# A change to a kernel

A Trainium2 kernel in raw Bass. Each change is traced through the code before it is run; then its result is given, and at the end why.

## The inputs

The reference program's inputs, by name, type and shape:

~~~text
L0_attn_x: float32 [4, 256, 256]
L0_attn_Wq: float32 [256, 256]
L0_attn_bq: float32 [256]
L0_attn_Wk: float32 [256, 256]
L0_attn_bk: float32 [256]
L0_attn_Wv: float32 [256, 256]
L0_attn_bv: float32 [256]
L0_attn_Wo: float32 [256, 256]
L0_attn_bo: float32 [256]
L0_ffn_router_weight: float32 [64, 256]
L0_ffn_gate_up_proj: float32 [64, 256, 192]
L0_ffn_down_proj: float32 [64, 96, 256]
L0_c: float32 [4, 256]
L0_wmod: float32 [256, 1536]
~~~

## The kernel

This version passes the check below. Parts that the changes do not touch are left out, as marked.

~~~python
import concourse.bass as bass
from concourse import mybir
from contextlib import ExitStack
def adaln_moe_program(nc, x, wqkvT, bias, woT, routerT, gate_up, down, cond, wmod,
                      rope, consts, token_ids, out):
    FP32, BF16, FP16 = mybir.dt.float32, mybir.dt.bfloat16, mybir.dt.float16
    I32, U32 = mybir.dt.int32, mybir.dt.uint32
    ACT, ALU, AX = mybir.ActivationFunctionType, mybir.AluOpType, mybir.AxisListType
    B, S, H = x.shape
    P = 128
    TPB = S // P
    HC = H // P
    NH = 16
    D = H // NH
    E, _, GU = gate_up.shape
    I = GU // 2
    K = 8
    CAP = 128
    TOK = B * S
    SLOTS = E * CAP
    ROW = H + 4
    NACC = 4
    ACCROWS = TOK + CAP
    EW = HC * (GU + 1) + H
    EARLY = 32
    GRP = 8
    SCALE = 1.0 / float(D) ** 0.5
    EPS = 1e-5
    FAR = -3.0e38
# ... lines 30 to 36 stand in the diff
            return ctx.enter_context(nc.sbuf_tensor(name, shape, dt))
        def sem(name):
            return ctx.enter_context(nc.semaphore(name))
        arena = sb("arena", [P, E * EW])
        x_sb = sb("x_sb", [P, B * TPB, H])
        gbB = sb("gbB", [P, B, H])
        rows = sb("rows", [P, TPB, ROW])
        cst = sb("cst", [P, 4 * P + NH + E])
        ident = cst[:, 0:P]
        tok = sb("tok", [P, B * TPB + 1], I32)
        router_sb = sb("router_sb", [P, HC, E])
        zero_row = sb("zero_row", [P, ROW])
        expert_w = arena[:, :].rearrange("p (e w) -> p e w", w=EW)
        NXE = 8
        stage = sb("stage", [P, NXE * (ROW + 5) + 2 * HC * CAP + 6 * I + 2 * CAP + NACC * H])
# ... lines 52 to 77 left out
        SC = TPB * S - P
        scratch = region(arena, EARLY * EW, E * EW)
        probT = scratch([2, 4 * SC])
        v_aug = scratch([TPB, NH, 32])
        qT = scratch([NH // 2, S], FP16)
        h1T = scratch([HC, S])
        xn = scratch([TPB, H])
        rope1 = scratch([TPB, 2 * H])
        rope2 = scratch([2 * H])
        q_split = scratch([TPB, NH, 4, D], FP16)
        k_split = scratch([TPB, NH, 4, D], FP16)
        att_sb = scratch([2, 512])
        att_tok = scratch([TPB, H])
# ... lines 91 to 101 stand in the diff
        before = region(arena, at, at + NH * S // 4)
        bias_p = before([3, P], BF16, parts=4 * H // P)
        at += NH * S // 4 + HC * S + TPB * H + (TPB + 1) * 2 * H + TPB * NH * 4 * D
        before = region(arena, at, at + 8 * H)
        bias_f = before([2, P], parts=4 * H // P)
        early = region(stage, 0, stage.shape[1])
        rope_sb = sb("rope_sb", [P, TPB, 2, D])
        kz = sb("kz", [P, NH, S], FP16)
# ... lines 110 to 116 left out
        onesb = sb("onesb", [P, P], BF16)[:, :]
        pickb = early([NH, P], BF16)
        ones3 = early([P], BF16, parts=3)
# ... lines 120 to 125 stand in the diff
        dump = h2T
        rs1 = sb("rs1", [P, 4, B * TPB])
        mv2 = sb("mv2", [P, TPB, 2])
        rs2 = sb("rs2", [P, 4, TPB])
        rmax = sb("rmax", [P, TPB, NH])
        negr = early([TPB, NH])
        neg2 = early([TPB, P // NH, NH], BF16)
        negT = early([S], BF16)
        rden = sb("rden", [P, TPB, NH])
        logit = early([TPB, E])
        logit_rep = early([TPB, E])
        top8 = sb("top8", [P, TPB, K])
        exp8 = sb("exp8", [P, TPB, K])
        sum8 = sb("sum8", [P, TPB])
# ... lines 140 to 144 left out
        bank = [ctx.enter_context(nc.psum_tensor(f"bank{i}", [P, 512], FP32)) for i in range(8)]
# ... lines 146 to 157 left out
        s_mb = sem("mod_broadcast")
# ... lines 159 to 172 left out
        a_mod = sem("mod_rows_copied")
# ... lines 174 to 193 left out
        p_s1 = sem("scores_for_max")
        v_max = sem("max_taken")
        v_neg = sem("neg_max_split")
        p_negT = sem("neg_max_T")
        a_negT = sem("neg_max_T_ready")
        p_s2 = sem("scoresT_in_bank")
        a_exp = sem("probs_ready")
        p_pv = sem("pv_done")
# ... lines 202 to 204 left out
        p_attT = sem("attT_in_bank")
        a_attT = sem("attT_ready")
# ... lines 207 to 213 stand in the diff
        v_top = sem("top8_ready")
        a_sum = sem("sum8_ready")
# ... lines 216 to 221 left out
        g_free = sem("rows_free")
# ... lines 223 to 246 left out
        ALL = range(TPB)
        chunks = [(g, 0, 4, 0) for g in range(4)] + [(g, i0, 2, 1) for g in range(4) for i0 in (0, 2)]
        def back_bank(what, alt):
# ... lines 250 to 255 stand in the diff
        block = ctx.enter_context(nc.Block())
        def linker(eng, chain):
            n = [0]
            def link(ins):
                n[0] += 1
                ins.then_inc(chain, 1)
                eng.wait_ge(chain, n[0])
# ... lines 263 to 267 left out
        def _(sp):
            wm = wmod.rearrange("(k p) n -> p k n", p=P)
            xr = x.rearrange("b (t p) h -> p (b t) h", p=P)
            sp.dma_start(x_sb[:, 0:TPB, :], xr[:, 0:TPB, :]).then_inc(s_x0, 16)
            sp.dma_start(condT[:, 0, :, :], cond).then_inc(s_ct, 16)
            sp.dma_start(wmod_sb[:, :, 0:2 * H], wm[:, :, 0:2 * H]).then_inc(s_m0, 16)
            sp.dma_start(bias_f[:, 0, :], bias).then_inc(s_bias, 16)
            sp.dma_start(cst[:, :], consts).then_inc(s_c, 16)
            sp.dma_start(wqkv_sb, wqkvT.rearrange("(k p) n -> p k n", p=P)).then_inc(s_w, 16)
            sp.dma_start(rope_sb[:, :, :, :], rope.rearrange("(t p) a d -> p t a d", p=P)).then_inc(s_rt, 16)
            sp.dma_start(tok[:, :], token_ids).then_inc(s_rt, 16)
            sp.dma_start(x_sb[:, TPB:, :], xr[:, TPB:, :]).then_inc(s_x, 16)
            sp.wait_ge(g_bias, 1)
# ... lines 281 to 283 left out
            sp.dma_start(wmod_sb[:, :, 2 * H:], wm[:, :, 2 * H:]).then_inc(s_m, 16)
            sp.dma_start(wo_sb, woT.rearrange("(k p) n -> p k n", p=P)).then_inc(s_w2, 16)
            sp.dma_start(router_sb[:, :, :], routerT.rearrange("(k p) n -> p k n", p=P)).then_inc(s_w2, 16)
            def load_experts(e0, n, s):
                some = bass.ds(e0, n)
                for k in range(HC):
                    sp.dma_start(expert_w[:, some, k * (GU + 1):k * (GU + 1) + GU],
                                 gate_up[some, k * P:(k + 1) * P, :].rearrange("e p f -> p e f")).then_inc(s, 16)
                sp.dma_start(expert_w[0:I, some, HC * (GU + 1):EW],
                             down[some, :, :].rearrange("e i h -> i e h")).then_inc(s, 16)
            sp.wait_ge(s_zero, 1)
            def fill_slots(n):
                sp.dma_start(slot_rows[n * 1024:(n + 1) * 1024, :].rearrange("(e c) r -> c e r", c=CAP),
                             zero_row[:, None, :].broadcast_to([P, 8, ROW])).then_inc(s_fill, 16)
            for n in range(2):
                fill_slots(n)
# ... lines 300 to 306 stand in the diff
            for a in range(NACC):
                sp.dma_start(sums[a].rearrange("(n p) h -> p n h", p=P),
                             zero_row[:, None, 0:H].broadcast_to([P, ACCROWS // P, H])).then_inc(s_fill, 16)
            for e0 in range(0, EARLY, GRP):
                load_experts(e0, GRP, s_ew)
            sp.wait_ge(v_slot, B * TPB)
            load_experts(EARLY, GRP, s_lw[0])
            sp.wait_ge(g_scat, 16 * K * B * TPB)
            def load_slots(i, j, first):
                e = GRP * i + j
                if not first:
                    sp.wait_ge(v_meta, e - GRP + 1)
                    sp.wait_ge(p_xeT, e - GRP + 1)
                sp.dma_start(xe[:, j, :], slot_rows.rearrange("(e c) r -> c e r", c=CAP)[:, e, :]).then_inc(xe_ld[j], 16)
# ... lines 321 to 332 left out
            for a in range(NACC):
                sp.wait_ge(added[a], 16 * adds_before(E, a))
# ... lines 335 to 338 left out
            for b in range(B):
                sp.wait_ge(v_out, b + 1)
                sp.dma_start(out[b].rearrange("(t p) h -> p t h", p=P), x_sb[:, bass.ts(b, TPB), :]).then_inc(s_out, 16)
            sp.wait_ge(s_out, 16 * B)
        @block.gpsimd
        def _(pool):
# ... lines 345 to 355 left out
            def fresh_rows(b):
                nc.gpsimd.memset(rows[:, :, H + 3:H + 4], 0.0)
                nc.gpsimd.tensor_copy(rows[:, :, H + 2:H + 3].bitcast(I32),
                                      tok[:, TPB * b:TPB * (b + 1)].rearrange("p (t o) -> p t o", o=1)).then_inc(g_free, 1)
# ... lines 360 to 367 left out
            nc.gpsimd.tensor_copy(identb, ident)
# ... lines 369 to 371 left out
            nc.gpsimd.tensor_copy(pickb[:, :, :], cst[:, 4 * P:4 * P + NH, None].broadcast_to([P, NH, P])).then_inc(g_csts, 1)
# ... lines 373 to 377 left out
                                          router_sb[:, k, e0:e1].rearrange("p (e o) -> p e o", o=1)).then_inc(g_rcol, 1)
            router_columns(0, EARLY)
# ... lines 380 to 399 stand in the diff
                if n == 1:
                    pool.wait_ge(p_s2, 12 * c + 7)
                elif n == 2:
                    pool.wait_ge(p_s2, 12 * c + 10)
                elif n == 3:
                    pool.wait_ge(p_s2, 12 * c + 12)
                elif n == 4:
                    pool.wait_ge(p_pv, 4 * c + 4)
                elif n == 5:
                    pool.wait_ge(p_attq, TPB * c + TPB)
                elif n == 6:
                    pool.wait_ge(p_s1, 12 * it + 2)
                elif n == 7:
                    pool.wait_ge(p_o, it)
                elif n == 8:
                    pool.wait_ge(p_s1, 12 * it + 5)
                elif n == 9:
                    pool.wait_ge(v_x2, it)
                elif n == 10:
                    pool.wait_ge(v_max, 12 * it + 4)
                elif n == 11:
                    pool.wait_ge(p_s1, 12 * it + 6)
                elif n == 12:
                    pool.wait_ge(v_max, 12 * it + 6)
                elif n == 13:
                    pool.wait_ge(p_log, it)
                elif n == 14:
                    pool.wait_ge(v_sel, it)
                elif n == 15:
                    pool.wait_ge(v_max, 12 * it + 10)
            def scatter(b):
# ... lines 431 to 436 stand in the diff
                    pool.wait_ge(g_sent, b + 1)
# ... lines 438 to 443 stand in the diff
                            beside(b, K * t + k)
                        elif b == B - 2:
                            beside_last_attention(K * t + k)
                        pool.indirect_dma_start(
                            slot_rows, bass.IndirectOffsetOnAxis(ap=idx[:, t, k:k + 1], axis=0),
                            src[:, t, :], None, bounds_check=SLOTS - 1, oob_is_err=False).then_inc(g_scat, 16)
# ... lines 450 to 455 left out
            def add_expert(e):
# ... lines 457 to 460 left out
                pool.indirect_dma_start(
                    sums[a], bass.IndirectOffsetOnAxis(ap=meta[:, j, 2:3].bitcast(U32), axis=0),
                    ye[:, j % NACC, :], None, bounds_check=ACCROWS - 1, oob_is_err=True,
                    compute_op=ALU.add).then_inc(added[a], 16)
# ... lines 465 to 467 left out
        def _(act):
            link, clear = linker(act, ach)
            act.wait_ge(s_ct, 16)
            nc.scalar.activation(condT[:, 1, :, :], condT[:, 0, :, :], ACT.Tanh, scale=0.5).then_inc(a_tanh, 1)
# ... lines 472 to 478 left out
            def front(it):
                act.wait_ge(p_xnT, it + 1)
                for k in range(HC):
                    nc.scalar.activation(h1T[:, k, :], bank[3][:, k * S:(k + 1) * S], ACT.Identity,
                                         bias=modT[:, k, bass.ts(it, 1)], scale=modT[:, 2 + k, bass.ts(it, 1)]).then_inc(a_h1T, 1)
            def high(it, t):
                act.wait_ge(v_rope, TPB * it + t + 1)
                nc.scalar.activation(q_split[:, t, :, 0:2, :], rope_part(t, 0), ACT.Copy).then_inc(a_hi, 1)
                nc.scalar.activation(k_split[:, t, :, 0::2, :], rope_part(t, 1), ACT.Copy).then_inc(a_hi, 1)
            def softmax(b, it):
                n = 0
                for g in range(4):
                    if g >= 2:
                        act.wait_ge(p_pv, 4 * b + g - 1)
                    for part in range(3):
                        act.wait_ge(p_s2, 12 * b + n + 1)
                        dst = probT[:, g % 2, part * 512:(part + 1) * 512]
                        nc.scalar.activation(dst, bank[4 + n % 3][:, :], ACT.Exp, scale=SCALE).then_inc(a_exp, 1)
# ... lines 497 to 499 left out
                    if g >= 2:
                        half = g - 2
                        act.wait_ge(p_pv, 4 * b + 2 * half + 2)
                        nc.scalar.activation(att_sb[:, half, :], bank[7][:, :], ACT.Copy).then_inc(a_att, 1)
            def v_copy(it):
                act.wait_ge(p_v, TPB * (it + 1))
                nc.scalar.activation(v_aug[:, :, :, 0:D], bank[3][:, :].rearrange("p (t h d) -> p t h d", t=TPB, h=NH),
                                     ACT.Copy).then_inc(a_vaug, 1)
            def k_copy(it, t):
                act.wait_ge(p_qkT, 4 * it + 2 * t + 2)
                src = bank16[(0, 3)[t]].rearrange("p (g q) -> p g q", q=P)
                for half in range(2):
                    r = slice(64 * half, 64 * half + 64)
                    nc.scalar.activation(kz[r, half::2, t * P:(t + 1) * P], src[r, :, :], ACT.Copy).then_inc(a_kT, 1)
            def att_copy(ts, n, alt):
                act.wait_ge(p_attT, n)
                q = slice(ts[0] * P, (ts[-1] + 1) * P)
                nc.scalar.activation(attT[:, :, q], back_bank("attT", alt)[:, :].rearrange("p (k q) -> p k q", k=HC)[:, :, q],
                                     ACT.Copy).then_inc(a_attT, 1)
# ... lines 519 to 529 stand in the diff
                    nc.scalar.activation(exp8[:, t, :], top8[:, t, :], ACT.Exp, bias=rows[:, t, H:H + 1],
                                         accum_out=sum8[:, t:t + 1]).then_inc(a_sum, 1)
            def negs(it):
                act.wait_ge(p_negT, it + 1)
                nc.scalar.activation(negT, bankb[0][:, 0:S], ACT.Copy).then_inc(a_negT, 1)
            def statistics(n0, n1):
                for n in range(n0, n1):
                    link(nc.scalar.activation(dump[:, n % TPB, :], x_sb[:, n, :], ACT.Identity, scale=1.0 / H,
                                              accum_out=mv1[:, n, 0:1]))
                link(nc.scalar.activation(neg_mean[:, n0:n1], mv1[:, n0:n1, 0], ACT.Copy, scale=-1.0 / float(H) ** 0.5))
                for n in range(n0, n1):
                    last = nc.scalar.activation(dump[:, n % TPB, :], x_sb[:, n, :], ACT.Square, scale=1.0 / float(H) ** 0.5,
                                                bias=neg_mean[:, n:n + 1], accum_out=mv1[:, n, 1:2])
# ... lines 543 to 553 left out
            v_copy(0)
            k_copy(0, 0)
            k_copy(0, 1)
# ... lines 557 to 563 stand in the diff
            def one_round(it, more):
                softmax(it - 1, it)
                v_copy(it)
                k_copy(it, 0)
                att_copy(ALL, it, 0)
                k_copy(it, 1)
# ... lines 570 to 576 stand in the diff
                clear()
                one_round(it, True)
            clear()
            one_round(B - 1, False)
            softmax(B - 1, None)
# ... lines 582 to 591 stand in the diff
                s = GRP * i + j
                if not last:
# ... lines 594 to 596 left out
                    nc.scalar.activation(xeT[:, j % 2, :], bank[j % 2][:, 0:HC * CAP], ACT.Copy).then_inc(a_xeT, 1)
                if not (first and j < 1) and not (last and j > 0):
# ... lines 599 to 603 left out
                    nc.scalar.activation(tanhg[:, q % 2, :], bank[2 + q % 2][:, 0:I], ACT.Tanh, scale=0.5).then_inc(a_tg, 1)
                    if not first:
                        act.wait_ge(v_ye, s - GRP + (j == 0))
                    nc.scalar.activation(gatew[:, q:q + 1], bank[2 + q % 2][:, GU:GU + 1], ACT.Exp,
                                         bias=meta[:, q, 0:1]).then_inc(a_w, 1)
                if not (first and j < 2) and not (last and j > 1):
# ... lines 610 to 613 left out
                    nc.scalar.activation(hidT[:, q % 2, :], bank[4 + q % 2][0:I, 0:CAP], ACT.Copy).then_inc(a_hidT, 1)
# ... lines 615 to 622 left out
        def _(pe):
            mm = nc.tensor.matmul
            def keep_warm(n, idle=bank[0]):
                for _ in range(n):
                    mm(idle[:, :], onesb, onesb[:, None, :].broadcast_to([P, 4, P]), start=True, stop=True)
# ... lines 628 to 631 left out
            for n in range(4):
                for k in range(HC):
                    last = mm(bank[4][:, n * B:(n + 1) * B], wmod_sb[:, k, n * P:(n + 1) * P], condT[:, 3, k, :],
# ... lines 635 to 637 left out
            def mod_columns(n0, n1):
                pe.wait_ge(s_m, 16)
                for n in range(n0, n1):
                    c = (n - 4 + HC) % (4 * HC)
                    for k in range(HC):
                        last = mm(bank[7][:, c * B:(c + 1) * B], wmod_sb[:, k, n * P:(n + 1) * P], condT[:, 3, k, :],
                                  start=k == 0, stop=k == HC - 1)
# ... lines 645 to 651 stand in the diff
                    pe.wait_ge(a_kT, 2 * TPB * it)
                pe.wait_ge(v_xn, it + 1)
                for t in range(TPB):
                    for k in range(HC):
                        last = nc.tensor.transpose(bank[3][:, k * S + t * P:k * S + (t + 1) * P],
                                                   xn[:, t, k * P:(k + 1) * P], ident)
                last.then_inc(p_xnT, 1)
            def qkv(it, t, what=(0, 1)):
                pe.wait_ge(a_h1T, HC * (it + 1))
                for n in what:
                    dst, c0, c1 = ((bank[1 + t][:, :], 0, 2 * H), (bank[3][:, t * H:(t + 1) * H], 2 * H, 3 * H))[n]
                    for k in range(HC):
                        mm(dst, h1T[:, k, t * P:(t + 1) * P], wqkv_sb[:, k, c0:c1], start=k == 0, stop=False)
                    if isinstance(it, int) and it == 0 and t == 0:
# ... lines 666 to 676 left out
            def scores_for_max(it, n0, n1, b):
                for n in range(n0, n1):
                    g, i0, nh, qt = chunks[n]
                    if n in (0, 4):
                        pe.wait_ge(v_qT, TPB * it + qt + 1)
                        pe.wait_ge(a_kT, 2 * (TPB * it + qt + 1))
                    heads = groups[g][i0:i0 + nh]
                    bk = bank[4 + n % 3]
                    if n >= 3:
                        pe.wait_ge(v_max, 12 * it + n - 2)
                    w = (qt + 1) * P
                    view = bk[:, 0:len(heads) * w].rearrange("p (h k) -> p h k", k=w)
                    mm(view[:, :, w - P:w], identb, maskb[:, None, :].broadcast_to([P, len(heads), P]),
                       start=True, stop=False, skip_group_check=True)
                    for i, h in enumerate(heads):
                        last = mm(view[:, i, :], qT[:, h // 2, qt * P:(qt + 1) * P], kz[:, h, 0:w],
                                  start=False, stop=i == len(heads) - 1, skip_group_check=True)
# ... lines 694 to 699 stand in the diff
                last.then_inc(p_negT, 1)
            def attend(b):
                pe.wait_ge(a_negT, b + 1)
                n = 0
                def pv(g):
# ... lines 705 to 709 left out
                    for kt in range(TPB):
                        for i, h in enumerate(groups[g]):
                            c = (g % 2) * S
                            src = (probT[:, g % 2, i * S:(i + 1) * S] if kt == 0 else
                                   probT[:, g % 2, 4 * S + i * P:4 * S + (i + 1) * P])
                            last = mm(bank[7][32 * i:32 * i + 32, c + kt * P:c + S], v_aug[:, kt, h, :], src,
                                      start=kt == 0, stop=kt == TPB - 1, skip_group_check=True)
                    last.then_inc(p_pv, 1)
                for g in range(4):
                    for heads, kt in ((groups[g][0:2], 0), (groups[g][2:4], 0), (groups[g], 1)):
# ... lines 720 to 731 left out
                        last.then_inc(p_s2, 1)
# ... lines 733 to 736 left out
            def att_transposes(b):
                pe.wait_ge(a_att, 2 * b + 2)
                for t in range(TPB):
                    for g in range(4):
                        last = nc.tensor.transpose(bank[4 + t][:, g * P:(g + 1) * P],
                                                   att_sb[:, g // 2, (g % 2) * S + t * P:(g % 2) * S + (t + 1) * P], ident)
                    last.then_inc(p_attq, 1)
            def out_transposes(b, ts, alt):
                for t in ts:
                    pe.wait_ge(v_att, TPB * b + t + 1)
                    for k in range(HC):
                        last = nc.tensor.transpose(back_bank("attT", alt)[:, k * S + t * P:k * S + (t + 1) * P],
                                                   att_tok[:, t, k * P:(k + 1) * P], ident)
                last.then_inc(p_attT, 1)
            def o_proj(ts, n, alt):
                pe.wait_ge(a_attT, n)
                for t in ts:
                    dst = back_bank("o", alt)[:, t * H:(t + 1) * H]
                    for k in range(HC):
# ... lines 756 to 770 stand in the diff
                                  router_sb[:, k, :], start=k == 0, stop=k == HC - 1)
                last.then_inc(p_log, 1)
            def ranks(ts, n, alt):
                pe.wait_ge(v_sel, n)
                for t in ts:
                    dst = back_bank("router", alt)[:, 256 + t * E:256 + (t + 1) * E]
                    mm(dst, prefixb, sel[:, t, :], start=True, stop=False)
                    last = mm(dst, onesb, seen[:, t, :], start=False, stop=True)
                last.then_inc(p_cum, 1)
            def one_round(it, more):
# ... lines 781 to 785 left out
                out_transposes(b, ALL, 0)
                scores_for_max(it, 0, 2, b)
                o_proj(ALL, it, 0)
# ... lines 789 to 815 stand in the diff
            qkv(0, 0, (0,))
            qkv(0, 1, (0,))
# ... lines 818 to 824 left out
            scores_for_max(0, 0, 3, None)
            front(1)
            scores_for_max(0, 3, 6, None)
            qkv(1, 0, (0,))
            scores_for_max(0, 6, 9, None)
            mod_transpose()
            qkv(1, 0, (1,))
            scores_for_max(0, 9, 12, None)
# ... lines 833 to 837 left out
            pe.wait_ge(a_mod, 1)
# ... lines 839 to 841 left out
            attend(B - 1)
            att_transposes(B - 1)
# ... lines 844 to 854 stand in the diff
            pe.wait_ge(g_rcol, HC)
            pe.wait_ge(s_ew, 16 * 3 * EARLY // GRP)
            def expert_steps(i, j, first, last_):
                s = GRP * i + j
                if not last_:
# ... lines 860 to 862 left out
                    for k in range(HC):
                        last = nc.tensor.transpose(bank[j % 2][:, k * CAP:(k + 1) * CAP], xe[:, j, k * P:(k + 1) * P], ident)
# ... lines 865 to 875 left out
                if not (first and j < 2) and not (last_ and j > 1):
# ... lines 877 to 880 left out
                    nc.tensor.transpose(bank[4 + q % 2][0:I, 0:CAP], hid[:, q % 2, :], ident).then_inc(p_hidT, 1)
# ... lines 882 to 907 left out
        def _(dve):
# ... lines 909 to 913 left out
            V.tensor_scalar(condT[:, 3, :, :], condT[:, 2, :, :], 0.5, None, ALU.mult).then_inc(v_silu, 1)
            def statistics(n0, n1):
# ... lines 916 to 919 left out
                V.tensor_scalar(rs1[:, 0, n0:n1], mv1[:, n0:n1, 1], EPS, None, ALU.add).then_inc(v_var1, 1)
            def refine(rs):
                link(V.scalar_tensor_tensor(rs[:, 1, :], rs[:, 2, :], -0.5, rs[:, 2, :], ALU.mult, ALU.mult))
                link(V.tensor_tensor(rs[:, 1, :], rs[:, 1, :], rs[:, 0, :], ALU.mult))
                link(V.scalar_tensor_tensor(rs[:, 3, :], rs[:, 1, :], 1.5, rs[:, 2, :], ALU.add, ALU.mult))
# ... lines 925 to 927 left out
            refine(rs1[:, :, 0:TPB])
            def modulation_front():
                dve.wait_ge(p_modT, 1)
                modv = bank[4][:, 0:4 * B].rearrange("p (n b) -> p n b", b=B)
                link(V.tensor_copy(modT[:, 0:2, :], modv[:, 0:2, :]))
# ... lines 933 to 942 stand in the diff
                V.scalar_tensor_tensor(g, mod_t[:, 1, :, :], 0.25, mod_t[:, 0, :, :], ALU.max,
                                       ALU.mult).then_inc(v_mod, 1)
            def normalise(it):
                for t in range(TPB):
                    n = TPB * it + t
                    ins = V.tensor_scalar(xn[:, t, :], x_sb[:, n, :], mv1[:, n, 0:1], rs1[:, 3, bass.ts(n, 1)],
                                          ALU.subtract, ALU.mult)
# ... lines 950 to 953 left out
            def rope_tile(it, t):
                dve.wait_ge(p_qkv, TPB * it + t + 1)
                qk = bank[1 + t][:, :]
                pairs = qk.rearrange("p (m i two) -> p m i two", i=D // 2, two=2)
                r2 = rope2.rearrange("p (m i two) -> p m i two", i=D // 2, two=2)
# ... lines 959 to 966 left out
                V.tensor_tensor(rope1[:, t, :], rope1[:, t, :], rope2, ALU.add).then_inc(v_rope, 1)
                dve.wait_ge(v_rope, TPB * it + t + 1)
            def low(it, t):
                dve.wait_ge(a_hi, 2 * (TPB * it + t + 1))
                link(V.tensor_tensor(q_split[:, t, :, 2:4, :], rope_part(t, 0), q_split[:, t, :, 0:2, :], ALU.subtract))
                V.tensor_tensor(k_split[:, t, :, 1::2, :], rope_part(t, 1), k_split[:, t, :, 0::2, :],
                                ALU.subtract).then_inc(v_split, 1)
            def q_copy(it, t):
                dve.wait_ge(p_qkT, 4 * it + 2 * t + 1)
                src = bank16[(1, 2)[t]].rearrange("p (g q) -> p g q", q=P)
                V.tensor_copy(qT[:, :, t * P:(t + 1) * P], src).then_inc(v_qT, 1)
            def maxima(it, n0, n1):
                for n in range(n0, n1):
                    g, i0, nh, qt = chunks[n]
                    par, half = g // 2, g % 2
                    dve.wait_ge(p_s1, 12 * it + n + 1)
                    w = (qt + 1) * P
                    src = bank[4 + n % 3][:, 0:nh * w].rearrange("p (h k) -> p h k", k=w)
                    h0 = par + 8 * half + 2 * i0
                    V.tensor_reduce(rmax[:, qt, h0:h0 + 2 * nh - 1:2], src, AX.X, ALU.max).then_inc(v_max, 1)
            def split_maxima(it):
                dve.wait_ge(v_max, 12 * (it + 1))
                link(V.tensor_scalar(negr[:, :, :], rmax[:, :, :], -1.0, None, ALU.mult))
                link(V.tensor_copy(neg2[:, :, 0, :], negr[:, :, :]))
                V.tensor_tensor(neg2[:, :, 1, :], negr[:, :, :], neg2[:, :, 0, :], ALU.subtract).then_inc(v_neg, 1)
            def attention_out(b):
                for t in range(TPB):
                    dve.wait_ge(p_attq, TPB * b + t + 1)
                    src = bank[4 + t][:, :].rearrange("p (m c) -> p m c", c=32)
                    link(V.reciprocal(rden[:, t, :], src[:, :, D]))
                    dst = att_tok[:, t, :].rearrange("p (m par d) -> p par m d", par=2, d=D)
                    V.tensor_tensor(dst, src[:, :, 0:D].rearrange("p (par m) d -> p par m d", par=2),
                                    rden[:, t, :].rearrange("p (par m o) -> p par m o", par=2, o=1).broadcast_to([P, 2, NH // 2, D]),
                                    ALU.mult).then_inc(v_att, 1)
            def residual(b, ts, n, alt):
                dve.wait_ge(p_o, n)
                dve.wait_ge(s_mb, 32)
# ... lines 1004 to 1028 stand in the diff
                    link(V.max(top8[:, t, :], logit[:, t, :]))
                V.tensor_scalar(rows[:, a, H:H + 1], top8[:, a, 0:1], -1.0, None, ALU.mult).then_inc(v_top, 1)
                for t in ts:
                    link(V.match_replace(logit_rep[:, t, :], top8[:, t, :], logit[:, t, :], FAR))
                last = V.tensor_tensor(sel[:, a, :], logit[:, a, :], logit_rep[:, a, :], ALU.not_equal)
                for t in ts:
                    if t + 1 < TPB:
                        link(last)
                        last = V.tensor_tensor(seen[:, t + 1, :], seen[:, t, :], sel[:, t, :], ALU.add)
                last.then_inc(v_sel, 1)
                dve.wait_ge(v_sel, n)
            def slots(b, ts, n, alt):
                a = tiles(ts)
                dve.wait_ge(p_cum, n)
                rank = back_bank("router", alt)[:, 256:256 + TPB * E].rearrange("p (t e) -> p t e", t=TPB)[:, a, :]
                link(V.scalar_tensor_tensor(code[:, 0, a, :], rank, float(CAP), sel[:, a, :], ALU.is_le, ALU.mult))
                base = cst[:, None, 4 * P + NH:4 * P + NH + E].broadcast_to([P, len(ts), E])
                V.scalar_tensor_tensor(code[:, 1, a, :], rank, -1.0, base, ALU.mult, ALU.add).then_inc(v_rank, 1)
                dve.wait_ge(v_rank, n + 1)
                link(V.tensor_tensor(code[:, 0, a, :], code[:, 0, a, :], code[:, 1, a, :], ALU.mult))
                if len(ts) == TPB:
                    link(V.tensor_tensor(seen[:, 0, :], seen[:, TPB - 1, :], sel[:, TPB - 1, :], ALU.add))
                for t in ts:
                    link(V.max(code8[:, t, :], code[:, 0, t, :]))
                dve.wait_ge(a_sum, TPB * b + ts[-1] + 1)
                link(V.reciprocal(rows[:, a, H + 1], sum8[:, a]))
                for t in ts:
                    V.tensor_scalar(slot_idx[:, t, :], code8[:, t, :], -1.0, float(BIGSLOT), ALU.mult, ALU.add).then_inc(v_slot, 1)
# ... lines 1057 to 1060 left out
            def link(ins):
                chain_count[0] += 1
                plain_link(ins)
# ... lines 1064 to 1072 stand in the diff
            dve.wait_ge(v_rank, 1)
            link(V.memset(neg2[:, :, :, :], 0.0))
# ... lines 1075 to 1084 left out
            refine(rs1[:, :, TPB:2 * TPB])
# ... lines 1086 to 1090 left out
            V.tensor_scalar(rs1[:, 0, 2 * TPB:], mv1[:, 2 * TPB:, 1], EPS, None, ALU.add).then_inc(v_var1, 1)
            maxima(0, 4, 12)
            split_maxima(0)
            dve.wait_ge(a_rs1, 3)
            refine(rs1[:, :, 2 * TPB:])
            def one_round(it, more):
# ... lines 1097 to 1101 left out
                if more:
                    normalise(it + 1)
                q_copy(it, 0)
                attention_out(b)
# ... lines 1106 to 1118 stand in the diff
            clear()
            one_round(B - 1, False)
# ... lines 1121 to 1132 stand in the diff
                if not last_:
                    dve.wait_ge(xe_ld[j], 16 * i + 16)
# ... lines 1135 to 1137 left out
                if not (first and j < 1) and not (last_ and j > 0):
                    q = (j - 1) % GRP
                    gu = bank[2 + q % 2]
# ... lines 1141 to 1143 left out
                    link(V.scalar_tensor_tensor(hid0[:, q % 2, :], tanhg[:, q % 2, :], 1.0, gu[:, 0:I], ALU.add, ALU.mult))
                    V.scalar_tensor_tensor(hid[:, q % 2, :], hid0[:, q % 2, :], 0.5, gu[:, I:GU],
                                           ALU.mult, ALU.mult).then_inc(v_hid, 1)
                if not (first and j < 3):
# ... lines 1148 to 1152 left out
                    V.tensor_scalar(ye[:, q % NACC, :], bank[6 + q % 2][:, 0:H], gatew[:, q:q + 1], meta[:, q, 1:2],
                                    ALU.mult, ALU.mult).then_inc(v_ye, 1)
# ... lines 1155 to 1182 left out
def kernel(**inputs):
# ... lines 1184 to 1188 left out
    B, S, H = a["attn_x"].shape
    D, P, E, CAP = 16, 128, a["ffn_router_weight"].shape[0], 128
# ... lines 1191 to 1228 left out
~~~

## The check

Each version is built for the chip and then run in the instruction-level simulator with its race detector on. The run must end, and the outputs must be finite and agree with the reference within bounds. A version can fail by a data race, a semaphore race, a deadlock, NaN or inf, wrong values, a read of memory that it has not written, or a refusal by the build. The simulator fills memory that was never written with NaN and refuses most reads of bytes that still belong to an earlier tile.

## Change 1, to the kernel above

~~~diff
--- before.py
+++ after.py
@@ -30,7 +30,7 @@
     BIGSLOT = 2 * SLOTS
     slot_rows = nc.dram_tensor("slot_rows", [SLOTS, ROW], FP32, kind="Internal").ap()
     sums = [nc.dram_tensor(f"sum{a}", [ACCROWS, H], FP32, kind="Internal").ap() for a in range(NACC)]
-    mod_dram = nc.dram_tensor("mod_rows", [B, 4 * H], FP32, kind="Internal").ap()
+    mod_dram = nc.dram_tensor("mod_rows", [B, 2 * H], FP32, kind="Internal").ap()
     ctx = ExitStack()
     with ctx:
         def sb(name, shape, dt=FP32):
@@ -91,11 +91,11 @@
         attT = scratch([HC, S])
         wqkv_sb = scratch([HC, 3 * H])
         wo_sb = scratch([HC, H])
-        modB = scratch([B, 3 * H])
+        gaB = scratch([B, H])
         h2T = scratch([HC, S])
-        mod_cols = scratch([B, 4 * HC])
+        gates = scratch([B, 2 * HC])
         mod_t = scratch([2, B, 2 * HC])
-        mod_rows = scratch([P], parts=B * 4 * HC)
+        mod_rows = scratch([P], parts=B * 2 * HC)
         before = region(arena, EARLY * EW, EARLY * EW + 2 * 4 * SC)
         wmod_sb = before([HC, 6 * H])
         at = EARLY * EW + 2 * 4 * SC + TPB * NH * 32
@@ -120,6 +120,7 @@
         bias3 = early([4 * H], BF16, parts=3)
         condT = sb("condT", [P, 4, HC, B])
         modT = sb("modT", [P, 4, B])
+        modT2 = sb("modT2", [P, 4, B])
         stats = sb("stats", [P, B * TPB, 6])
         mv1 = sb("mv1", [P, B * TPB, 2])
         neg_mean = sb("neg_mean", [P, B * TPB])
@@ -207,7 +208,10 @@
         p_o = sem("o_proj_done")
         v_x2 = sem("x2_variance")
         a_rs2 = sem("rstd2_guess")
-        v_h2 = sem("h2_ready")
+        v_nm = sem("rstd2_and_mean_ready")
+        a_xn2 = sem("xn2_ready")
+        p_rows = sem("h2_rows_in_bank")
+        a_rows = sem("h2_rows_ready")
         p_h2T = sem("h2T_in_bank")
         a_h2T = sem("h2T_ready")
         p_log = sem("logits_in_bank")
@@ -250,6 +254,7 @@
             return bank[{"attT": (6, 3), "o": (7, 1), "h2T": (0, 2), "router": (7, 1)}[what][alt]]
         def tiles(ts):
             return slice(ts[0], ts[-1] + 1)
+        r2 = rope2.rearrange("p (t h) -> p t h", t=TPB)
         def rope_part(t, n):
             return (rope1[:, t, n * H:(n + 1) * H].rearrange("p (h o d) -> p h o d", h=NH, o=1)
                     .broadcast_to([P, NH, 2, D]))
@@ -300,7 +305,7 @@
             sp.wait_ge(a_mod, 1)
             sp.dma_start(mod_dram.rearrange("b (n p) -> (b n) p", p=P), mod_rows[:, :]).then_inc(s_md, 16)
             sp.wait_ge(s_md, 16)
-            sp.dma_start(modB, mod_dram[None, :, H:4 * H].broadcast_to([P, B, 3 * H])).then_inc(s_mb, 16)
+            sp.dma_start(gaB, mod_dram[None, :, H:2 * H].broadcast_to([P, B, H])).then_inc(s_mb, 16)
             sp.dma_start(gbB[:, :, :], mod_dram[None, :, 0:H].broadcast_to([P, B, H])).then_inc(s_mb, 16)
             for n in range(2, 8):
                 fill_slots(n)
@@ -380,20 +385,24 @@
             pool.wait_ge(s_fill, 16 * (8 + NACC))
             def beside_last_attention(n):
                 c = B - 1
-                if n in (1, 2, 3, 4):
-                    pool.wait_ge(p_s2, 12 * c + 3 + 2 * n)
-                elif n in (5, 6):
-                    pool.wait_ge(p_pv, 4 * c + n - 2)
-                elif n == 7:
+                if n == 1:
+                    pool.wait_ge(v_neg, B)
+                elif n in (2, 3, 4, 5, 6, 7):
+                    pool.wait_ge(p_s2, 12 * c + 2 * n - 3)
+                elif n in (8, 9):
+                    pool.wait_ge(p_pv, 4 * c + n - 5)
+                elif n == 10:
                     pool.wait_ge(p_attq, TPB * B)
-                elif n == 8:
+                elif n == 11:
                     pool.wait_ge(p_attT, B)
-                elif n == 9:
+                elif n == 12:
                     pool.wait_ge(p_o, B)
-                elif n == 10:
-                    pool.wait_ge(p_attT, B + 1)
-                elif n == 11:
+                elif n == 13:
                     pool.wait_ge(v_x2, B)
+                elif n == 14:
+                    pool.wait_ge(v_nm, B)
+                elif n == 15:
+                    pool.wait_ge(p_h2T, B)
             def beside(b, n):
                 c = b + 1
                 it = b + 2
@@ -431,6 +440,7 @@
                 src, idx = rows, slot_idx
                 pool.wait_ge(g_free, b + 1)
                 if b < B - 1:
+                    pool.wait_ge(a_rows, b + 1)
                     pool.wait_ge(v_slot, TPB * (b + 1))
                     nc.gpsimd.tensor_copy(sent_idx[:, :, :], slot_idx[:, :, :])
                     nc.gpsimd.tensor_copy(sent[:, :, :], rows[:, :, :]).then_inc(g_sent, 1)
@@ -438,6 +448,8 @@
                     fresh_rows(b + 1)
                     src, idx = sent, sent_idx
                 for t in range(TPB):
+                    if b == B - 1:
+                        pool.wait_ge(a_rows, B + t)
                     pool.wait_ge(v_slot, TPB * b + t + 1)
                     for k in range(K):
                         if b < B - 2:
@@ -519,11 +531,23 @@
             def rstd(ts, n):
                 act.wait_ge(v_x2, n)
                 rstd_guess(rs2[:, :, tiles(ts)]).then_inc(a_rs2, 1)
-            def h2_copy(ts, n, alt):
+            def h2_normalise(b, ts, n):
+                act.wait_ge(v_nm, n)
+                for t in ts:
+                    nc.scalar.activation(r2[:, t, :], x_sb[:, TPB * b + t, :], ACT.Identity, bias=rs2[:, 1, t:t + 1],
+                                         scale=rs2[:, 3, t:t + 1]).then_inc(a_xn2, 1)
+            def h2_copy(b, ts, n, alt):
                 act.wait_ge(p_h2T, n)
                 q = slice(ts[0] * P, (ts[-1] + 1) * P)
-                nc.scalar.activation(h2T[:, :, q], back_bank("h2T", alt)[:, :].rearrange("p (k q) -> p k q", k=HC)[:, :, q],
-                                     ACT.Copy).then_inc(a_h2T, 1)
+                for k in range(HC):
+                    src = back_bank("h2T", alt)[:, k * S:(k + 1) * S]
+                    nc.scalar.activation(h2T[:, k, q], src[:, q], ACT.Identity, bias=modT2[:, k, bass.ds(b, 1)],
+                                         scale=modT2[:, HC + k, bass.ds(b, 1)]).then_inc(a_h2T, 1)
+            def rows_copy(b, ts, n, alt):
+                act.wait_ge(p_rows, n)
+                act.wait_ge(g_free, b + 1)
+                src = back_bank("h2T", alt)[:, :].rearrange("p (t h) -> p t h", t=TPB)
+                nc.scalar.activation(rows[:, tiles(ts), 0:H], src[:, tiles(ts), :], ACT.Copy).then_inc(a_rows, 1)
             def exp_sums(ts, n):
                 act.wait_ge(v_top, n)
                 for t in ts:
@@ -557,7 +581,7 @@
             front(1)
             statistics(3 * TPB, B * TPB)
             act.wait_ge(p_modR, 1)
-            nc.scalar.activation(mod_rows[:, :], bank[7][0:B * 4 * HC, P:2 * P], ACT.Copy).then_inc(a_mod, 1)
+            nc.scalar.activation(mod_rows[:, :], bank[7][0:B * 2 * HC, P:2 * P], ACT.Copy).then_inc(a_mod, 1)
             negs(0)
             act.wait_ge(v_var1, 3)
             rstd_guess(rs1[:, :, 2 * TPB:]).then_inc(a_rs1, 1)
@@ -570,7 +594,9 @@
                 if more:
                     front(it + 1)
                 rstd(ALL, it)
-                h2_copy(ALL, it, 0)
+                h2_normalise(it - 1, ALL, it)
+                h2_copy(it - 1, ALL, it, 0)
+                rows_copy(it - 1, ALL, it, 0)
                 exp_sums(ALL, it)
                 negs(it)
             with act.Fori(1, B - 1) as it:
@@ -582,10 +608,14 @@
             for t in ALL:
                 att_copy((t,), B + t, t)
             rstd((0,), B)
-            h2_copy((0,), B, 0)
+            h2_normalise(B - 1, (0,), B)
+            h2_copy(B - 1, (0,), B, 0)
             rstd((1,), B + 1)
+            h2_normalise(B - 1, (1,), B + 1)
+            rows_copy(B - 1, (0,), B, 0)
             exp_sums((0,), B)
-            h2_copy((1,), B + 1, 1)
+            h2_copy(B - 1, (1,), B + 1, 1)
+            rows_copy(B - 1, (1,), B + 1, 1)
             exp_sums((1,), B + 1)
             nc.scalar.preload_act_table_set("exp_and_others")
             def expert_steps(i, j, first, last):
@@ -645,7 +675,7 @@
                 last.then_inc(p_mod, 1)
             def mod_transpose():
                 pe.wait_ge(v_mod, 1)
-                nc.tensor.transpose(bank[7][0:B * 4 * HC, P:2 * P], mod_cols.rearrange("p b n -> p (b n)"),
+                nc.tensor.transpose(bank[7][0:B * 2 * HC, P:2 * P], gates.rearrange("p b n -> p (b n)"),
                                     ident).then_inc(p_modR, 1)
             def front(it):
                 if not isinstance(it, int) or it > 0:
@@ -694,6 +724,8 @@
                     last.then_inc(p_s1, 1)
             def neg_transposes(it):
                 pe.wait_ge(v_neg, it + 1)
+                if not isinstance(it, int) or it > 0:
+                    pe.wait_ge(a_rows, it)
                 for t in range(TPB):
                     last = nc.tensor.transpose(bankb[0][:, t * P:(t + 1) * P],
                                                neg2[:, t, :, :].rearrange("p c h -> p (c h)"), identb)
@@ -756,15 +788,21 @@
                         mm(dst, attT[:, k, t * P:(t + 1) * P], wo_sb[:, k, :], start=k == 0, stop=False)
                     last = mm(dst, ones3, bias3[:, 3 * H:4 * H], start=False, stop=True)
                 last.then_inc(p_o, 1)
-            def h2_transposes(ts, n, alt):
-                pe.wait_ge(v_h2, n)
-                for t in ts:
+            def h2_transposes(b, ts, n, alt):
+                for t in ts:
+                    pe.wait_ge(a_xn2, TPB * b + t + 1)
                     for k in range(HC):
                         last = nc.tensor.transpose(back_bank("h2T", alt)[:, k * S + t * P:k * S + (t + 1) * P],
-                                                   rows[:, t, k * P:(k + 1) * P], ident)
+                                                   r2[:, t, k * P:(k + 1) * P], ident)
                 last.then_inc(p_h2T, 1)
+            def rows_transposes(ts, alt):
+                for t in ts:
+                    for k in range(HC):
+                        last = nc.tensor.transpose(back_bank("h2T", alt)[:, t * H + k * P:t * H + (k + 1) * P],
+                                                   h2T[:, k, t * P:(t + 1) * P], ident)
+                last.then_inc(p_rows, 1)
             def router(ts, n, alt):
-                pe.wait_ge(a_h2T, n)
+                pe.wait_ge(a_h2T, HC * n)
                 for t in ts:
                     for k in range(HC):
                         last = mm(back_bank("router", alt)[:, t * E:(t + 1) * E], h2T[:, k, t * P:(t + 1) * P],
@@ -789,27 +827,26 @@
                 scores_for_max(it, 2, 5, b)
                 if more:
                     front(it + 1)
-                    keep_warm(4)
                     qkv(it + 1, 0)
                 else:
-                    keep_warm(12)
+                    keep_warm(8)
                 scores_for_max(it, 5, 7, b)
-                keep_warm(2)
-                h2_transposes(ALL, it, 0)
-                scores_for_max(it, 7, 8, b)
+                h2_transposes(b, ALL, it, 0)
+                scores_for_max(it, 7, 9, b)
                 router(ALL, it, 0)
-                scores_for_max(it, 8, 11, b)
+                rows_transposes(ALL, 0)
+                scores_for_max(it, 9, 11, b)
                 if more:
                     qkv(it + 1, 1, (0,))
                 else:
-                    keep_warm(6)
+                    keep_warm(4)
                 ranks(ALL, it, 0)
                 scores_for_max(it, 11, 12, b)
                 if more:
                     qkv(it + 1, 1, (1,))
-                keep_warm(4 if more else 8)
+                else:
+                    keep_warm(6)
                 neg_transposes(it)
-                keep_warm(3, bank[4])
             front(0)
             keep_warm(2)
             pe.wait_ge(s_w, 16)
@@ -844,11 +881,16 @@
             for t in ALL:
                 out_transposes(B - 1, (t,), t)
                 o_proj((t,), B + t, t)
-            for t in ALL:
-                keep_warm(4)
-                h2_transposes((t,), B + t, t)
-                router((t,), B + t, t)
-                ranks((t,), B + t, t)
+            keep_warm(4)
+            h2_transposes(B - 1, (0,), B, 0)
+            router((0,), B, 0)
+            rows_transposes((0,), 0)
+            keep_warm(2)
+            h2_transposes(B - 1, (1,), B + 1, 1)
+            ranks((0,), B, 0)
+            router((1,), B + 1, 1)
+            rows_transposes((1,), 1)
+            ranks((1,), B + 1, 1)
             pe.wait_ge(v_slot, TPB * B)
             pe.wait_ge(g_scat, 16 * K * B * TPB)
             keep_warm(7)
@@ -933,10 +975,11 @@
                 V.tensor_scalar(modT[:, 2:4, :], modv[:, 2:4, :], 1.0, None, ALU.add).then_inc(v_modT, 1)
             def modulation_columns():
                 dve.wait_ge(p_mod, 2)
-                link(V.tensor_copy(mod_cols, bank[7][:, 0:B * 4 * HC].rearrange("p (n b) -> p b n", b=B)))
-                cb = mod_cols[:, :, 3 * HC:4 * HC]
-                link(V.tensor_scalar(cb, cb, 1.0, None, ALU.add))
-                g = mod_cols[:, :, 0:2 * HC]
+                cols = bank[7][:, 0:B * 4 * HC].rearrange("p (n b) -> p n b", b=B)
+                link(V.tensor_copy(modT2[:, 0:HC, :], cols[:, 2 * HC:3 * HC, :]))
+                link(V.tensor_scalar(modT2[:, HC:2 * HC, :], cols[:, 3 * HC:4 * HC, :], 1.0, None, ALU.add))
+                g = gates
+                link(V.tensor_copy(g, bank[7][:, 0:B * 2 * HC].rearrange("p (n b) -> p b n", b=B)))
                 link(V.tensor_scalar(mod_t[:, 0, :, :], g, 0.0, 2.0, ALU.is_ge, ALU.mult))
                 link(V.tensor_scalar(mod_t[:, 0, :, :], mod_t[:, 0, :, :], 1.0, None, ALU.subtract))
                 link(V.scalar_tensor_tensor(mod_t[:, 1, :, :], g, -1.0, g, ALU.mult, ALU.max))
@@ -1004,25 +1047,21 @@
                 for_all = tiles(ts)
                 xb = x_sb[:, bass.ds(TPB * b + ts[0], len(ts)), :]
                 link(V.tensor_tensor(r2[:, for_all, :], back_bank("o", alt)[:, :].rearrange("p (t h) -> p t h", t=TPB)[:, for_all, :],
-                                     mrow(b, 0, ts), ALU.mult))
+                                     mrow(b, ts), ALU.mult))
                 link(V.tensor_tensor(xb, xb, r2[:, for_all, :], ALU.add))
                 for t in ts:
                     link(V.bn_stats(stats[:, t, :], x_sb[:, TPB * b + t, :]))
                 for t in ts:
                     link(V.bn_aggr(mv2[:, t, :], stats[:, t, :]))
                 V.tensor_scalar(rs2[:, 0, for_all], mv2[:, for_all, 1], EPS, None, ALU.add).then_inc(v_x2, 1)
-            def hidden_rows(b, ts, n):
+            def finish_rstd(ts, n):
+                a = tiles(ts)
+                dve.wait_ge(a_rs2, n)
+                refine(rs2[:, :, a])
+                V.scalar_tensor_tensor(rs2[:, 1, a], mv2[:, a, 0], -1.0, rs2[:, 3, a], ALU.mult, ALU.mult).then_inc(v_nm, 1)
+            def picks(b, ts, n, alt):
                 a = tiles(ts)
                 dve.wait_ge(g_free, b + 1)
-                dve.wait_ge(a_rs2, n)
-                refine(rs2[:, :, a])
-                for t in ts:
-                    link(V.tensor_scalar(r2[:, t, :], x_sb[:, TPB * b + t, :], mv2[:, t, 0:1], rs2[:, 3, t:t + 1],
-                                         ALU.subtract, ALU.mult))
-                link(V.tensor_tensor(r2[:, a, :], r2[:, a, :], mrow(b, 2, ts), ALU.mult))
-                V.tensor_tensor(rows[:, a, 0:H], r2[:, a, :], mrow(b, 1, ts), ALU.add).then_inc(v_h2, 1)
-            def picks(ts, n, alt):
-                a = tiles(ts)
                 dve.wait_ge(p_log, n)
                 link(V.tensor_copy(logit[:, a, :], back_bank("router", alt)[:, 0:TPB * E].rearrange("p (t e) -> p t e", t=TPB)[:, a, :]))
                 for t in ts:
@@ -1064,9 +1103,8 @@
             def clear():
                 chain_count[0] = 0
                 plain_clear()
-            r2 = rope2.rearrange("p (t h) -> p t h", t=TPB)
-            def mrow(b, n, ts):
-                return modB[:, bass.ts(b, 1), n * H:(n + 1) * H].broadcast_to([P, len(ts), H])
+            def mrow(b, ts):
+                return gaB[:, bass.ts(b, 1), :].broadcast_to([P, len(ts), H])
             normalise(0)
             modulation_front()
             V.memset(seen[:, :, :], 0.0).then_inc(v_rank, 1)
@@ -1106,13 +1144,19 @@
                 q_copy(it, 1)
                 maxima(it, 0, 2)
                 residual(b, ALL, it, 0)
-                maxima(it, 2, 4)
-                hidden_rows(b, ALL, it)
-                maxima(it, 4, 8)
-                picks(ALL, it, 0)
-                maxima(it, 8, 12)
-                split_maxima(it)
-                slots(b, ALL, it, 0)
+                maxima(it, 2, 3)
+                finish_rstd(ALL, it)
+                maxima(it, 3, 9)
+                picks(b, ALL, it, 0)
+                if more:
+                    maxima(it, 9, 12)
+                    split_maxima(it)
+                    slots(b, ALL, it, 0)
+                else:
+                    maxima(it, 9, 10)
+                    slots(b, ALL, it, 0)
+                    maxima(it, 10, 12)
+                    split_maxima(it)
             with dve.Fori(1, B - 1) as it:
                 clear()
                 one_round(it, True)
@@ -1121,12 +1165,12 @@
             clear()
             attention_out(B - 1)
             residual(B - 1, (0,), B, 0)
-            hidden_rows(B - 1, (0,), B)
+            finish_rstd((0,), B)
             residual(B - 1, (1,), B + 1, 1)
-            picks((0,), B, 0)
+            finish_rstd((1,), B + 1)
+            picks(B - 1, (0,), B, 0)
             slots(B - 1, (0,), B, 0)
-            hidden_rows(B - 1, (1,), B + 1)
-            picks((1,), B + 1, 1)
+            picks(B - 1, (1,), B + 1, 1)
             slots(B - 1, (1,), B + 1, 1)
             def expert_steps(i, j, first, last_):
                 s = GRP * i + j
~~~

### Trace

1. Hunks in diff order.
- `mod_dram` becomes `[B, 2*H]`.
- Scratch: `modB`→`gaB [B,H]`, `mod_cols`→`gates [B,2*HC]`, `mod_rows` on `B*2*HC` partitions.
- `modT2 [P,4,B]` is added.
- Semaphores: `v_h2` goes; `v_nm`, `a_xn2`, `p_rows`, `a_rows` come.
- `r2` moves to program level, a view of `rope2`.
- SP loads `gaB` from columns H:2H.
- Pool: `beside_last_attention` is renumbered; `scatter` gains `a_rows` waits.
- ACT: `h2_normalise` writes `r2`; `h2_copy` applies scale and shift per k; `rows_copy` moves bank 0 or 2 to `rows`; the mod_rows copy shrinks; new call order.
- PE: `mod_transpose` shrinks; `neg_transposes` waits `a_rows`; `h2_transposes` reads `r2`; `rows_transposes` is new; the router waits `HC*n`; the `keep_warm` calls move.
- DVE: `modT2` and `gates` are filled; `hidden_rows` gives way to `finish_rstd`; `picks` gets `g_free`; `mrow` shrinks; the order of rounds and of the tail changes.

2. Shapes. `att_sb` and `h2T` as `[HC, S]` in one 512-column bank, with `modT2` holding 4 column groups, imply HC=2, H=256, S=256, TPB=2. `r2` covers 2*H = TPB*H columns, so the view fits `rope2`. `modT2[:, 0:HC]` and `[:, HC:2*HC]` fill all 4 groups.

3. Modulation columns. `c = (n - 4 + HC) % (4 * HC)`. The old rows used H:2H for the first gate, 2H:3H as the addend and 3H:4H (plus one) as the factor. The new code takes `cols[:, 2*HC:3*HC]` as bias and `cols[:, 3*HC:4*HC]` + 1 as scale, and keeps columns 0:2*HC as gates. These match. `gaB` reads H:2H and `gbB` 0:H of the shortened DRAM rows, which is in bounds. Are the `modT2` bytes written before ACT reads them? Both writes are linked before the `v_mod` increment; `mod_transpose` waits `v_mod`, and ACT waits `p_modR` before the rounds. Ordered.

4. `r2` between engines. DVE `residual` writes `r2` and its add reads it under `link`; then `v_x2` rises, ACT `rstd` follows, DVE `finish_rstd` raises `v_nm`, and `h2_normalise` writes `r2` after `act.wait_ge(v_nm, n)`. PE waits `a_xn2 >= TPB*b+t+1`: in round 1, b=0, values 1 and 2; in the tail, 2(B-1)+1 and 2(B-1)+2. ACT adds two per round, then one and one. May the next `rope2` write overtake the transposes? `picks` waits `p_log`, raised by a matmul behind those transposes, and the tensor engine page has matmuls finishing in program order. The top of the round (1097 to 1101) is left out, but it follows that wait on DVE.

5. `finish_rstd` arithmetic. `refine` links its last write of `rs2[:,3]`; then `rs2[:,1] = mean * -1 * rstd`. Identity with scale rstd and bias -mean*rstd gives the normalised row. All operands are SBUF, and bias and scale are `[P,1]`. Legal.

6. Counts. `a_h2T` grows by HC per `h2_copy`, so round it reaches HC*it, and the tail HC*B and HC*(B+1); the router waits `HC * n`. `p_rows` and `a_rows` grow by one: it in the rounds, B and B+1 in the tail. Pool waits `a_rows >= b+1` for b<B-1 and B+t in the tail. Both agree.

7. Deadlock in a round. PE scores 2..4 need `v_max` up to 12*it+2 (DVE maxima 0..1). `h2_transposes` needs `finish_rstd`, which comes after `maxima(it, 2, 3)`, whose scores chunk 2 PE has already issued. Scores 7, 8 need `v_max` up to 12*it+6, within `maxima(it, 3, 9)`. Scores 9, 10 need up to 12*it+8, also there. `ranks` needs `v_sel` after `picks`. With `more` false, `slots` sits after maxima 9 and needs `p_cum`, from a PE instruction that needs no later maxima. No cycle shows. Pool's `v_neg >= B` at n=1 depends on split_maxima of round B-1, which does not wait on that scatter.

8. Bank 0 in a round with `more` true. `h2_transposes(..., 0)` fills bank 0; `h2_copy` reads it; the router's `a_h2T >= HC*it` puts both reads before `rows_transposes(ALL, 0)`, which refills bank 0. `rows_copy` reads it after `p_rows`. The next bank 0 write visible is `neg_transposes` (`bankb[0]`), behind `pe.wait_ge(a_rows, it)`. Between them stand scores (banks 4 to 6), `qkv(it+1, 1, ...)` (banks 2 and 3) and `ranks` (bank 7). This case is covered.

9. Bank 0 when `more` is false, it=B-1. Does the else arm leave bank 0 alone? `def keep_warm(n, idle=bank[0])` runs `mm(idle[:, :], onesb, ..., start=True, stop=True)` over all 512 columns of bank 0. The order on PE is `rows_transposes(ALL, 0)`, `scores_for_max(it, 9, 11, b)`, `keep_warm(4)`. The waits in between are `v_max` 12*it+7 and 12*it+8, raised by DVE within `maxima(it, 3, 9)`, with no dependence on `rows_copy`. The wait on `a_rows` comes only in `neg_transposes`, after `keep_warm(4)` and `keep_warm(6)`. Thus `keep_warm(4)` writes bank 0 while ACT's `rows_copy` reads it, unordered. The old `keep_warm(6)` here stood after a router that had waited for the only bank 0 read; the new second use of bank 0 removed that cover.

10. Tail. PE issues `rows_transposes((0,), 0)` into bank 0, then at once `keep_warm(2)` with the default bank 0, no wait between. ACT meanwhile runs `rstd((1,))` and `h2_normalise` for tile 1 before `rows_copy(B - 1, (0,), B, 0)`, which waits only for `p_rows >= B`. The overwriting matmuls are ready as soon as the transposes have issued, so the read meets them or their ones-products. A second instance, even plainer. The Trainium skill's PSUM page says two engines on one bank and quadrant at once raise a collision and that nothing arbitrates.

11. Remaining places. `h2T` as WAR: `rows_copy` waits `p_rows` before the next `h2_copy`, and the tail uses disjoint column halves. `rows` 0:H: ACT waits `g_free`, and Pool's copy waits `a_rows`. `keep_warm(8)` stands before `h2_transposes`, after scores that waited `a_kT`. The tail's `keep_warm(4)` precedes the bank 0 transposes.

12. Weighing. Semaphore counts, shapes and modulation order hold. The unordered pair in round B-1, `keep_warm(4)` writing bank 0 against ACT `rows_copy` reading it, is met first, and the tail's `keep_warm(2)` repeats it. The overwritten rows would also make values wrong, but the race detector should report the unordered accesses first. The forecast is a data race on PSUM bank 0.

Verdict before the run: it fails with a data race (chance of passing: 4 in 100).

### Result

The version failed with a data race.

~~~text
PsumBankConflict: PSUM bank conflict (core 0): Activation READ(bank0) and the earlier PE WRITE(bank0) both use PSUM bank 0, partitions 0-31, and nothing orders them: the earlier instruction is PE instruction #842 and engine Activation is only synchronized with PE instructions through #832.
Prior Instruction I-2466 :  PE Matmult out=[dt.float32@bank0_set:[[512, 128], [1, 512]]] in=[dt.bfloat16@onesb_set:[[128, 128], [0, 4], [1, 128]], dt.bfloat16@onesb_set:[[128, 128], [1, 128]]] start_tensor_calc=True stop_tensor_calc=True tile_size=(128, 128) tile_position=(0, 0) 
Current Instruction I-1370 : ACT Activation wait:S[rows_free]>=3 out=[dt.float32@rows_set:[[520, 128], [260, 2], [1, 256]]] in=[dt.float32@bank0_set:[[512, 128], [1, 512]], 0, 1, 0] func=ActivationFunctionType.Copy  update:S[h2_rows_ready]++1
~~~

## Trying a fix

Steps 9 and 10 found this. Instruction I-2466 is a `keep_warm` product into bank 0; I-1370 is `rows_copy` of round B-1, as its two-tile output shows. PE is ahead at #842, ACT synchronized only through #832. A repair must keep all three idle calls off bank 0.

~~~diff
--- before.py
+++ after.py
@@ -840,5 +840,5 @@
                     qkv(it + 1, 1, (0,))
                 else:
-                    keep_warm(4)
+                    keep_warm(4, bank[1])
                 ranks(ALL, it, 0)
                 scores_for_max(it, 11, 12, b)
@@ -846,5 +846,5 @@
                     qkv(it + 1, 1, (1,))
                 else:
-                    keep_warm(6)
+                    keep_warm(6, bank[1])
                 neg_transposes(it)
             front(0)
@@ -886,5 +886,5 @@
             router((0,), B, 0)
             rows_transposes((0,), 0)
-            keep_warm(2)
+            keep_warm(2, bank[4])
             h2_transposes(B - 1, (1,), B + 1, 1)
             ranks((0,), B, 0)
~~~

In round B-1 bank 1 was last read by `q_copy(it, 0)`, which PE has awaited through `v_qT`, and no further `qkv` fills it. In the tail bank 4 was last read by `attention_out`, awaited through `v_att`. Bank 0 is then next written behind a wait on `a_rows` or on the scatters. No count changes. The risk is a left-out use of these banks, or a second fault so far hidden; both look small. Chance of passing: 86 in 100.

The patched version passed the check.

The race detector reported no unordered pair in this run; the patched version was not run on a chip. The patch cures the fault: the three warm-up calls that stood between a refill of bank 0 and a wait on its reader leave that bank, and no wait is added. That banks 1 and 4 are free there was argued from the printed lines, with parts of `qkv` and of the rounds left out. The tail hunk was not tested alone. "must keep all three idle calls off bank 0" is false: a wait on `a_rows` before them would also order them. "as its two-tile output shows" is false for round B-1: `Fori` rounds also copy `ALL`.

## Why change 1 failed

The deciding rule, from the Trainium skill's PSUM page and the message, is that two engines on one bank and quadrant must be ordered. Before the change, `router` waited for `h2_copy`, the reader of what `h2_transposes` had put in the bank, ahead of the warm-up. A run on the chip could go wrong: the page gives a collision and wrong reads where the two overlap, and an overwrite before the read puts ones-products into `rows`.

The trace in hindsight. Step 9 decided it. The result bears it out.

False:
- Step 2: "`att_sb` and `h2T` as `[HC, S]`": `att_sb` is `scratch([2, 512])`. H=256 stands, since the message's row step is 260 = H+4.
- Step 9: "the only bank 0 read": `negs` also reads `bankb[0]`, which step 8 counts as bank 0. `h2_copy` was the only read of the transposed h2 tile.
- Step 10: "which waits only for `p_rows >= B`": `rows_copy` also waits `g_free >= b + 1`, here B.

Step 10's second fault, `keep_warm(2)`, is not in the message; the patched version moves it to `bank[4]`. Step 4 leaned on a round whose opening lines are left out, and step 8 on `qkv`, part of which is left out.

To carry over. When a change refills a PSUM bank later in a round, look at every warm-up matmul between the refill and the wait on its new reader, including the warm-up's default bank in each branch and in the tail.
